# Fake-quantised grouped convolution and dense layer with residual add

A Trainium2 kernel in raw Bass, and a series of changes to it. Each change is traced through the code, then its result is given.

The kernel walks 32 tiles, each holding one channel group of eight samples, and every engine runs its own instruction stream, ordered against the others only by semaphores. The tensor engine convolves high and low parts of x into the two slots of `conv_ps`, transposes the int16 levels of `a_int` into `turn_ps`, and multiplies `a_t` by the quantised kernel `kq` into `dense_ps`. The vector engine computes maxima and scales, rescales the dense result and adds the bias; the scalar engine rounds to levels and copies them out of PSUM; gpsimd forms the low parts and adds x into `o_sb`, which sync loads and stores. The eight blocks of the dense kernel pass through the four slots of `k_int` during the first tiles. Each ring slot is guarded by a count, and the helper `wait` skips any count that is not above zero.

## The reference

~~~python
import numpy as np
import jax
import jax.numpy as jnp
def _softmax(x, axis=-1):
    return jax.nn.softmax(x, axis=axis)
def _gelu(x):
    return jax.nn.gelu(x, approximate=True)
def _silu(x):
    return jax.nn.silu(x)
def _sigmoid(x):
    return jax.nn.sigmoid(x)
def _layernorm(x, axis=-1, eps=1e-05):
    m = jnp.mean(x, axis=axis, keepdims=True)
    v = jnp.var(x, axis=axis, keepdims=True)
    return (x - m) / jnp.sqrt(v + eps)
def _scatter_add(tgt, idx, src, axis=0):
    return tgt.at[idx].add(src)
def _segment_sum(src, seg, n):
    return jax.ops.segment_sum(src, seg, n)
kernel_name = 'mk_adaln_ffn_d1_seqx_r4_39654d'
def setup_inputs(seed: int=0):
    np.random.seed(seed)
    _w = jnp.asarray
    def _rec_inputs():
        import jax
        import jax.numpy as jnp
        _rk = jax.random.key(seed)
        x = -0.000125 + 0.9999 * jax.random.normal(jax.random.fold_in(_rk, 1), (64, 64, 1024), jnp.float32)
        _lenS = 64 - jax.random.randint(jax.random.fold_in(_rk, 7), (64,), 0, max(1, 64 // 4) + 1, jnp.int32)
        _lenS2 = 64 - jax.random.randint(jax.random.fold_in(_rk, 8), (64,), 0, max(1, 64 // 4) + 1, jnp.int32)
        cond_128 = 0.0061147 + 1.02565 * jax.random.normal(jax.random.fold_in(_rk, 11), (64, 128), jnp.float32)
        fside_S_0 = -0.022604 + 0.987366 * jax.random.normal(jax.random.fold_in(_rk, 12), (64,), jnp.float32)
        return (x, cond_128, fside_S_0)
    x, cond_128, fside_S_0 = _rec_inputs()
    def _L0_cond_setup():
        import jax, jax.numpy as jnp
        import numpy as np
        from jax import lax
        N, C_IN, L = (32, 64, 1024)
        C_OUT, K, GROUPS = (64, 9, 4)
        C_DIM, PAD, STRIDE = (128, 4, 1)
        key = jax.random.key(seed)
        k1, k2, k3, k4, k5 = jax.random.split(key, 5)
        x = jax.random.normal(k1, (N, C_IN, L), dtype=jnp.float32)
        c = jax.random.normal(k2, (N, C_DIM), dtype=jnp.float32)
        weight = jax.random.normal(k3, (C_OUT, C_IN // GROUPS, K), dtype=jnp.float32)
        c_weight = jax.random.normal(k4, (C_OUT, C_DIM), dtype=jnp.float32)
        bias = jax.random.normal(k5, (C_OUT,), dtype=jnp.float32)
        return {'x': x, 'c': c, 'weight': weight, 'c_weight': c_weight, 'bias': bias}
    _L0_cond_all = _L0_cond_setup()
    _L0_cond_in = {k: v for k, v in _L0_cond_all.items() if k in ('weight', 'c_weight')}
    del _L0_cond_all
    def _L0_ffn_setup():
        import jax, jax.numpy as jnp
        import numpy as np
        def _fake_quant(x, bits, axis):
            bound = float(2 ** (bits - 1) - 1)
            absmax = jax.lax.stop_gradient(jnp.max(jnp.abs(x), axis=axis, keepdims=True))
            scale = absmax / bound
            scale = jnp.where(scale == 0.0, jnp.ones_like(scale), scale)
            s = x / scale
            clipped = jnp.clip(s, -bound, bound)
            rounded = clipped + jax.lax.stop_gradient(jnp.round(clipped) - clipped)
            return rounded * scale
        key = jax.random.key(seed)
        k1, k2, k3 = jax.random.split(key, 3)
        B, S, D, F = (4, 512, 1024, 1024)
        x = jax.random.normal(k1, (B, S, D), dtype=jnp.float32)
        kernel = jax.random.normal(k2, (D, F), dtype=jnp.float32) / np.sqrt(D)
        bias = jax.random.normal(k3, (F,), dtype=jnp.float32) * 0.01
        return {'x': x, 'kernel': kernel, 'bias': bias}
    _L0_ffn_all = _L0_ffn_setup()
    _L0_ffn_in = {k: v for k, v in _L0_ffn_all.items() if k in ('kernel', 'bias')}
    del _L0_ffn_all
    return {'x': x, 'cond_128': cond_128, 'fside_S_0': fside_S_0, 'L0_cond_weight': _L0_cond_in['weight'], 'L0_cond_c_weight': _L0_cond_in['c_weight'], 'L0_ffn_kernel': _L0_ffn_in['kernel'], 'L0_ffn_bias': _L0_ffn_in['bias']}
def reference(x, cond_128, fside_S_0, L0_cond_weight, L0_cond_c_weight, L0_ffn_kernel, L0_ffn_bias):
    import jax
    import jax.numpy as jnp
    def _L0_cond_ref(x, c, weight, c_weight, bias):
        import jax, jax.numpy as jnp
        import numpy as np
        from jax import lax
        N, C_IN, L = (32, 64, 1024)
        C_OUT, K, GROUPS = (64, 9, 4)
        C_DIM, PAD, STRIDE = (128, 4, 1)
        out = lax.conv_general_dilated(x, weight, window_strides=(STRIDE,), padding=[(PAD, PAD)], dimension_numbers=('NCH', 'OIH', 'NCH'), feature_group_count=GROUPS)
        ctx = jnp.einsum('nd,od->no', c, c_weight)
        out = out + ctx[:, :, None] + bias[None, :, None]
        return out
    def _L0_ffn_ref(x, kernel, bias):
        import jax, jax.numpy as jnp
        import numpy as np
        def _fake_quant(x, bits, axis):
            bound = float(2 ** (bits - 1) - 1)
            absmax = jax.lax.stop_gradient(jnp.max(jnp.abs(x), axis=axis, keepdims=True))
            scale = absmax / bound
            scale = jnp.where(scale == 0.0, jnp.ones_like(scale), scale)
            s = x / scale
            clipped = jnp.clip(s, -bound, bound)
            rounded = clipped + jax.lax.stop_gradient(jnp.round(clipped) - clipped)
            return rounded * scale
        xq = _fake_quant(x, bits=8, axis=-1)
        kq = _fake_quant(kernel, bits=8, axis=0)
        y = jnp.einsum('bsd,df->bsf', xq, kq)
        bq16 = _fake_quant(bias, bits=16, axis=-1)
        y = y + bq16[None, None, :]
        out = _fake_quant(y, bits=8, axis=-1)
        return out
    x = x + _L0_ffn_ref(_L0_cond_ref(x, cond_128, L0_cond_weight, L0_cond_c_weight, fside_S_0), L0_ffn_kernel, L0_ffn_bias)
    return x
_drawn_inputs = setup_inputs
def setup_inputs(seed=0):
    import zlib
    import numpy as np
    out = dict(_drawn_inputs(seed))
    spreads = {}
    factors = {'L0_ffn_bias': 52.705}
    for name, (base, spread) in spreads.items():
        noise = np.random.default_rng([zlib.crc32(name.encode()), seed]).standard_normal(out[name].shape)
        drawn = base * np.exp(spread * noise) if base else spread * noise
        out[name] = jnp.asarray(drawn.astype(out[name].dtype))
    for name, factor in factors.items():
        out[name] = (out[name] * factor).astype(out[name].dtype)
    return out
~~~

## The kernel

This version passes the check below.

~~~python
from contextlib import ExitStack
import concourse.bass as bass
from concourse import mybir
ALU = mybir.AluOpType
ACT = mybir.ActivationFunctionType
F32 = mybir.dt.float32
F32R = mybir.dt.float32r
BF16 = mybir.dt.bfloat16
I16 = mybir.dt.int16
AX_X = mybir.AxisListType.X
P = 128
N, C, L = 64, 64, 1024
GROUPS, TAPS, C_DIM = 4, 9, 128
CG = C // GROUPS
Q = P // CG
BLOCKS = L // Q
WIN = BLOCKS + 1
PAD = TAPS // 2
NS = P // CG
TILES = N // NS * GROUPS
F = 1024
HALF = 512
NH = HALF // BLOCKS
JH = HALF // P
TINY = 2.0 ** -126
LAG = (2, 4)
TAIL = LAG[1] + 1
XWIN, XSPLIT, LEVELS, YRING, ORING, RSRING = 4, 3, 6, 5, 5, 8
KB = F // P
K_INT = 4
ACT_K = (1, 3)
DVE_K = (0, 2, 4, 5, 6, 7)
WARM = 2
LAST = TILES - 1
def build(nc, xw, xr, wt, cond_t, cw_t, cond_bias, ker, bias, out):
    with ExitStack() as ctx:
        def sb(name, shape, dt):
            return ctx.enter_context(nc.sbuf_tensor(name, shape, dt))
        def ps(name, shape, dt=F32):
            return ctx.enter_context(nc.psum_tensor(name, shape, dt))
        def sem(name):
            return ctx.enter_context(nc.semaphore(name))
        ident = sb("ident", [P, P], F32)
        ident_b = sb("ident_b", [P, P], BF16)
        ones = sb("ones", [P, P], F32)
        mask = sb("mask", [P, NS], F32)
        same = sb("same", [P, CG], F32)
        same_b = sb("same_b", [P, Q, CG], F32)
        warm = sb("warm", [P, 2], F32)
        select = sb("select", [P, N], F32R)
        w_raw = sb("w_raw", [P, 2, Q, GROUPS, CG], F32)
        w_hi = sb("w_hi", [P, 2, GROUPS, Q, CG], F32R)
        w_lo = sb("w_lo", [P, 2, GROUPS, Q, CG], F32R)
        condt = sb("condt", [C_DIM, N], F32)
        cond2 = sb("cond2", [C_DIM, 2, N], F32)
        cwt = sb("cwt", [C_DIM, C], F32)
        cbias = sb("cbias", [1, C], F32)
        ctx_r = sb("ctx_r", [P, C], F32R)
        ctx2 = sb("ctx2", [P, GROUPS, Q, CG], F32R)
        k_raw = sb("k_raw", [P, KB, Q * P], F32)
        k_max = sb("k_max", [P, KB], F32)
        k_scale = sb("k_scale", [P, KB], F32)
        k_inv = sb("k_inv", [P, KB], F32)
        k_int = sb("k_int", [P, K_INT, Q * P], I16)
        k_scale_b = sb("k_scale_b", [P, F], F32)
        kq = sb("kq", [P, Q, F], BF16)
        b_row = sb("b_row", [P, F], F32)
        b_stat = sb("b_stat", [P, 4], F32)
        b_int = sb("b_int", [P, F], I16)
        bq = sb("bq", [P, F], F32)
        xwin = sb("xwin", [P, XWIN, NS * WIN], F32)
        x_hi = sb("x_hi", [P, XSPLIT, NS, WIN], F32R)
        x_lo = sb("x_lo", [P, XSPLIT, NS, WIN], F32R)
        col_max = sb("col_max", [P, 2, NS, Q], F32)
        scale8 = sb("scale8", [P, 2, NS], F32)
        inv8 = sb("inv8", [P, 2, NS], F32)
        picked = sb("picked", [P, 2, NS], F32)
        row_scale = sb("row_scale", [P, RSRING], F32)
        a_int = sb("a_int", [P, 2, NS * BLOCKS], I16)
        a_t = sb("a_t", [P, LEVELS, Q, NS, CG], BF16)
        y = sb("y", [P, YRING, F], F32)
        y_max = sb("y_max", [P, 2], F32)
        y_scale = sb("y_scale", [P, 2], F32)
        y_inv = sb("y_inv", [P, 2], F32)
        y_int = sb("y_int", [P, 2, F], I16)
        o_sb = sb("o_sb", [P, ORING, F], F32)
        conv_ps = ps("conv_ps", [P, 2, 2, HALF])
        dense_ps = ps("dense_ps", [P, 2, HALF])
        small_ps = ps("small_ps", [P, HALF])
        spread_ps = small_ps[:, 0:NS * Q]
        cmax_ps = small_ps[:, NS * Q:NS * Q + NS]
        rmax_ps = small_ps[:, NS * Q + NS:NS * Q + 2 * NS]
        turn_ps = ps("turn_ps", [P, NS, P], I16)
        s = {name: sem(name) for name in (
            "cond_in", "b_in", "ones_made", "ident_made", "ident_b_made", "warm_made",
            "mask_made", "same_made", "same_b_made", "select_made", "cond_made", "ctx_mm",
            "ctx_rounded", "ctx_made", "w_hi_made", "w_lo_made",
            "k_max_made", "k_scale_made", "k_inv_made", "k_rounded_dve", "k_rounded_act",
            "k_turned", "k_taken", "b_max_made", "b_scale_made", "b_inv_made",
            "b_rounded", "b_made",
            "hi_made", "lo_made", "conv_made", "col_max_made", "col_max_masked",
            "max_spread", "row_max_made", "scale_made", "picked_made", "inv_made", "a_rounded", "a_turned",
            "a_made", "dense_made0", "dense_made1", "scaled0", "scaled1", "biased0", "biased1",
            "y_max_made", "y_scale_made", "y_inv_made", "y_rounded", "y_dequantised", "o_made", "last_rounded", "last_made")}
        w_in = [sem(f"w_in{i}") for i in range(2)]
        xwin_in = [sem(f"xwin_in{i}") for i in range(XWIN)]
        k_in = [sem(f"k_in{i}") for i in range(KB // 2)]
        x_in = [sem(f"x_in{i}") for i in range(ORING)]
        stored = [sem(f"stored{i}") for i in range(ORING)]
        def conv_cols(at):
            return conv_ps[:, at].rearrange("p h (n b) -> p (h n) b", b=BLOCKS)
        block = ctx.enter_context(nc.Block())
        def wait(eng, name, value):
            if value > 0:
                eng.wait_ge(s[name] if isinstance(name, str) else name, value)
        def there(t):
            return 0 <= t < TILES
        def half(h):
            return slice(h * HALF, (h + 1) * HALF)
        def nth(t, ring):
            return 16 * (t // ring + 1)
        def k_bank(user):
            return dense_ps[:, user % 2 if user < 5 else 1, :]
        K_USERS = (0, 1, 2, 3, "scale0", 4, 5, 6, 7, "scale1")
        def k_taken_of(what):
            return K_USERS.index(what) + 1 if what in K_USERS else 0
        @block.sync
        def _(sp):
            def load_k(pair):
                sp.dma_start(k_raw[:, 2 * pair:2 * pair + 2, :],
                             ker[2 * pair:2 * pair + 2].rearrange("f p d -> p f d")
                             ).then_inc(k_in[pair], 16)
            def load_xwin(t):
                wait(sp, "lo_made", t - XWIN + 1)
                sp.dma_start(xwin[:, t % XWIN, :], xw[t]).then_inc(xwin_in[t % XWIN], 16)
            for ch in range(2):
                sp.dma_start(w_raw[:, ch].rearrange("p q g o -> p (q g o)"), wt[ch]
                             ).then_inc(w_in[ch], 16)
            load_xwin(0)
            load_k(0)
            load_k(1)
            load_xwin(1)
            load_k(2)
            load_k(3)
            load_xwin(2)
            sp.dma_start(b_row[:], bias.partition_broadcast(P)).then_inc(s["b_in"], 16)
            load_xwin(3)
            def load_x(t):
                at = t % ORING
                if t >= ORING:
                    sp.wait_ge(stored[at], nth(t - ORING, ORING))
                sp.dma_start(o_sb[:, at, :], xr[t]).then_inc(x_in[at], 16)
            def store(t):
                sp.wait_ge(s["o_made"], t + 1)
                sp.dma_start(out[t], o_sb[:, t % ORING, :]).then_inc(stored[t % ORING], 16)
            def store_last():
                for h in range(2):
                    sp.wait_ge(s["last_made"], h + 1)
                    sp.dma_start(out[LAST][:, half(h)], o_sb[:, LAST % ORING, half(h)]
                                 ).then_inc(stored[LAST % ORING], 16)
            for k in range(1, TILES + TAIL + 1):
                if XWIN <= k + XWIN - 1 < TILES:
                    load_xwin(k + XWIN - 1)
                if there(k - TAIL + 2):
                    load_x(k - TAIL + 2)
                if 0 <= k - TAIL - 1 < LAST:
                    store(k - TAIL - 1)
            store_last()
            for at in range(ORING):
                sp.wait_ge(stored[at], nth(LAST - (LAST - at) % ORING, ORING)
                           + 16 * (at == LAST % ORING))
        @block.gpsimd
        def _(pool):
            pool.memset(ones[:], 1.0).then_inc(s["ones_made"], 1)
            pool.wait_ge(s["ones_made"], 1)
            pool.affine_select(out=ident[:], in_=ones[:], compare_op=ALU.is_equal, fill=0.0,
                               base=0, pattern=[[-1, P]], channel_multiplier=1
                               ).then_inc(s["ident_made"], 1)
            def split_w(ch):
                pool.wait_ge(s["w_hi_made"], ch + 1)
                pool.tensor_tensor(w_lo[:, ch], w_raw[:, ch].rearrange("p q g o -> p g q o"),
                                   w_hi[:, ch].bitcast(F32), ALU.subtract
                                   ).then_inc(s["w_lo_made"], 1)
            def split(t):
                wait(pool, "hi_made", t + 1)
                wait(pool, "conv_made", t - XSPLIT + 1)
                at = t % XSPLIT
                pool.tensor_tensor(x_lo[:, at].rearrange("p n b -> p (n b)"),
                                   xwin[:, t % XWIN, :],
                                   x_hi[:, at].bitcast(F32).rearrange("p n b -> p (n b)"),
                                   ALU.subtract).then_inc(s["lo_made"], 1)
            def add_x(t):
                at = t % ORING
                wait(pool, "y_dequantised", t + 1)
                pool.wait_ge(x_in[at], nth(t, ORING))
                pool.tensor_tensor(o_sb[:, at, :], y[:, t % YRING, :], o_sb[:, at, :], ALU.add
                                   ).then_inc(s["o_made"], 1)
            for ch in range(2):
                split_w(ch)
            for t in range(2):
                split(t)
            for k in range(TILES + TAIL):
                if there(k + 2):
                    split(k + 2)
                if 0 <= k - TAIL < LAST:
                    add_x(k - TAIL)
        @block.scalar
        def _(act):
            act.dma_start(condt[:], cond_t).then_inc(s["cond_in"], 16)
            act.dma_start(cwt[:], cw_t).then_inc(s["cond_in"], 16)
            act.dma_start(cbias[:], cond_bias.unsqueeze(0)).then_inc(s["cond_in"], 16)
            act.wait_ge(s["ones_made"], 1)
            act.activation(warm[:], ones[:, 0:2], ACT.Copy, scale=ones[:, 2:3]
                           ).then_inc(s["warm_made"], 1)
            act.wait_ge(s["ident_made"], 1)
            act.copy(ident_b[:], ident[:]).then_inc(s["ident_b_made"], 1)
            for part in range(2):
                rows = slice(part * N, (part + 1) * N)
                act.copy(select[rows, :], ident[rows, rows]).then_inc(s["select_made"], 1)
            act.wait_ge(s["cond_in"], 48)
            act.copy(cond2[:], condt[:].unsqueeze(1).to_broadcast([C_DIM, 2, N])
                     ).then_inc(s["cond_made"], 1)
            for ch in range(2):
                act.wait_ge(w_in[ch], 16)
                act.copy(w_hi[:, ch], w_raw[:, ch].rearrange("p q g o -> p g q o")
                         ).then_inc(s["w_hi_made"], 1)
            def round_x(t):
                wait(act, xwin_in[t % XWIN], nth(t, XWIN))
                wait(act, "conv_made", t - XSPLIT + 1)
                wait(act, "lo_made", t - XSPLIT + 1)
                act.copy(x_hi[:, t % XSPLIT].rearrange("p n b -> p (n b)"),
                         xwin[:, t % XWIN, :]).then_inc(s["hi_made"], 1)
            def k_round(fb):
                act.wait_ge(s["k_inv_made"], fb // 2 + 1)
                act.activation(k_int[:, fb % K_INT], k_raw[:, fb, :], ACT.Copy,
                               scale=k_inv[:, fb:fb + 1]).then_inc(s["k_rounded_act"], 1)
            def k_take(user):
                act.wait_ge(s["k_turned"], user + 1)
                what = K_USERS[user]
                if what in ("scale0", "scale1"):
                    ins = act.copy(k_scale_b[:, half(int(what[-1]))], k_bank(user))
                else:
                    ins = act.copy(kq[:, :, what * P:(what + 1) * P],
                                   k_bank(user).bitcast(I16).rearrange("b (q f) -> b q f", q=Q))
                ins.then_inc(s["k_taken"], 1)
            def bias_levels():
                act.wait_ge(s["b_inv_made"], 1)
                act.activation(b_int[:], b_row[:], ACT.Copy, scale=b_stat[:, 2:3]
                               ).then_inc(s["b_rounded"], 1)
                act.wait_ge(s["b_rounded"], 1)
                act.activation(bq[:], b_int[:], ACT.Copy, scale=b_stat[:, 1:2]
                               ).then_inc(s["b_made"], 1)
            def take_levels(t):
                wait(act, "a_turned", t + 1)
                wait(act, "dense_made0", t - LEVELS + 1)
                wait(act, "dense_made1", t - LEVELS + 1)
                act.copy(a_t[:, t % LEVELS].rearrange("b q j o -> b j q o"),
                         turn_ps[:].rearrange("b j (q o) -> b j q o", q=Q)
                         ).then_inc(s["a_made"], 1)
            def round_levels(t):
                at = t % 2
                wait(act, "inv_made", t + 1)
                wait(act, "a_turned", t - 1)
                for n in range(NS):
                    ins = act.activation(a_int[:, at, n * BLOCKS:(n + 1) * BLOCKS],
                                         conv_cols(at)[:, n, :], ACT.Copy,
                                         scale=inv8[:, at, n:n + 1])
                ins.then_inc(s["a_rounded"], 1)
            def quantise(t):
                wait(act, "y_inv_made", t + 1)
                wait(act, "y_dequantised", t - 1)
                act.activation(y_int[:, t % 2], y[:, t % YRING, :], ACT.Copy,
                               scale=y_inv[:, t % 2:t % 2 + 1]).then_inc(s["y_rounded"], 1)
                wait(act, "y_rounded", t + 1)
                act.activation(y[:, t % YRING, :], y_int[:, t % 2], ACT.Copy,
                               scale=y_scale[:, t % 2:t % 2 + 1]).then_inc(s["y_dequantised"], 1)
            def quantise_last():
                at = LAST % 2
                wait(act, "y_inv_made", LAST + 1)
                wait(act, "y_dequantised", LAST - 1)
                for h in range(2):
                    act.activation(y_int[:, at, half(h)], y[:, LAST % YRING, half(h)], ACT.Copy,
                                   scale=y_inv[:, at:at + 1]).then_inc(s["last_rounded"], 1)
            round_x(0)
            k_round(1)
            k_take(0)
            k_take(1)
            round_x(1)
            for k in range(TILES + TAIL - 1):
                if k == 2:
                    take_levels(1)
                    k_take(5)
                    k_take(6)
                    round_x(4)
                    bias_levels()
                elif k == 3:
                    k_take(7)
                    k_take(8)
                    take_levels(2)
                    round_x(5)
                else:
                    if k == 4:
                        k_take(9)
                    if there(k - 1):
                        take_levels(k - 1)
                    if there(k + 2):
                        round_x(k + 2)
                if k == 0:
                    k_round(3)
                    k_take(2)
                    k_take(3)
                    k_take(4)
                if there(k - TAIL):
                    quantise(k - TAIL)
                if there(k):
                    round_levels(k)
            quantise_last()
        @block.tensor
        def _(pe):
            def warm_up():
                for i in range(WARM):
                    pe.matmul(dense_ps[:, 1, :].rearrange("p (i f) -> p i f", f=P), ident[:],
                              ident[:].unsqueeze(1).to_broadcast([P, JH, P]),
                              start=True, stop=True)
            pe.wait_ge(s["ident_made"], 1)
            warm_up()
            pe.wait_ge(s["cond_made"], 1)
            pe.matmul(small_ps[:, 0:C], cond2[:].rearrange("d p n -> d (p n)"), cwt[:],
                      start=True, stop=False)
            pe.matmul(small_ps[:, 0:C], ones[0:1, :], cbias[:], start=False, stop=True
                      ).then_inc(s["ctx_mm"], 1)
            warm_up()
            def conv(t):
                at, g, n0 = t % 2, t % GROUPS, t // GROUPS * NS
                x_at = t % XSPLIT
                wait(pe, "a_rounded", t - 1)
                wait(pe, "hi_made", t + 1)
                for hs in range(2):
                    ns = slice(n0 + hs * NH, n0 + (hs + 1) * NH)
                    mm = pe.matmul(
                        conv_ps[:, at, hs, :].rearrange("p (n b) -> p n b", n=NH),
                        ctx2[:, g].rearrange("k q o -> k (q o)"),
                        select[:, ns].unsqueeze(2).to_broadcast([P, NH, BLOCKS]),
                        start=True, stop=False, skip_group_check=True)
                for x, w in ((x_hi, w_hi), (x_hi, w_lo), (x_lo, w_hi)):
                    if x is x_lo:
                        wait(pe, "lo_made", t + 1)
                    for ch in range(2):
                        for hs in range(2):
                            mm = pe.matmul(
                                conv_ps[:, at, hs, :].rearrange("p (n b) -> p n b", n=NH),
                                w[:, ch, g].rearrange("p q o -> p (q o)"),
                                x[:, x_at, hs * NH:(hs + 1) * NH, ch:ch + BLOCKS],
                                start=False, stop=False, skip_group_check=True)
                mm.then_inc(s["conv_made"], 1)
            def spread_max(t):
                wait(pe, "col_max_masked", t + 1)
                if t == 0:
                    pe.wait_ge(s["same_b_made"], 1)
                pe.matmul(spread_ps, same_b[:].rearrange("p q o -> p (q o)"),
                          col_max[:, t % 2].rearrange("p n q -> p (n q)"),
                          start=True, stop=True).then_inc(s["max_spread"], 1)
            def turn_levels(t):
                wait(pe, "a_rounded", t + 1)
                wait(pe, "a_made", t)
                for j in range(NS):
                    mm = pe.transpose(turn_ps[:, j, :].bitcast(BF16),
                                      a_int[:, t % 2, j * BLOCKS:(j + 1) * BLOCKS].bitcast(BF16),
                                      ident_b[:])
                mm.then_inc(s["a_turned"], 1)
            def dense(t, h):
                wait(pe, "a_made", t + 1)
                wait(pe, f"biased{h}", t)
                if t == 0:
                    pe.wait_ge(s["k_taken"], k_taken_of(f"scale{h}"))
                for q in range(Q):
                    mm = pe.matmul(dense_ps[:, h, :],
                                   a_t[:, t % LEVELS, q].rearrange("b j o -> b (j o)"),
                                   kq[:, q, half(h)], start=(q == 0), stop=(q == Q - 1))
                mm.then_inc(s[f"dense_made{h}"], 1)
            def k_turn(user):
                wait(pe, "k_taken", user if user > 5 else user - 1)
                what = K_USERS[user]
                if what in ("scale0", "scale1"):
                    h = int(what[-1])
                    pe.wait_ge(s["k_inv_made"], 2 * (h + 1))
                    for j in range(JH):
                        f = h * JH + j
                        mm = pe.matmul(k_bank(user)[:, j * P:(j + 1) * P],
                                       k_scale[:, f:f + 1].to_broadcast([P, P]), ident[:],
                                       start=True, stop=True)
                else:
                    if what in ACT_K:
                        pe.wait_ge(s["k_rounded_act"], ACT_K.index(what) + 1)
                    else:
                        pe.wait_ge(s["k_rounded_dve"], DVE_K.index(what) + 1)
                    for q in range(Q):
                        mm = pe.transpose(
                            k_bank(user).bitcast(BF16)[:, q * P:(q + 1) * P],
                            k_int[:, what % K_INT, q * P:(q + 1) * P].bitcast(BF16), ident_b[:])
                mm.then_inc(s["k_turned"], 1)
            pe.wait_ge(s["ident_b_made"], 1)
            pe.wait_ge(s["w_lo_made"], 2)
            pe.wait_ge(s["select_made"], 2)
            pe.wait_ge(s["ctx_made"], 2)
            def k_turns(first, last):
                for user in range(first, last + 1):
                    k_turn(user)
            for k in range(TILES + LAG[1]):
                if k == 4:
                    k_turn(9)
                if there(k):
                    conv(k)
                if k == 0:
                    k_turns(0, 1)
                if k == 1:
                    k_turns(2, 4)
                if k == 3:
                    k_turns(7, 8)
                if k in (2, 3, TILES):
                    dense(k - LAG[0], 0)
                    if k == TILES:
                        dense(k - LAG[1], 1)
                    turn_levels(k - 1)
                    if k == 2:
                        k_turns(5, 6)
                    if there(k):
                        spread_max(k)
                elif k == 1:
                    spread_max(k)
                    turn_levels(k - 1)
                else:
                    if there(k - 1):
                        turn_levels(k - 1)
                    if there(k - LAG[0]):
                        dense(k - LAG[0], 0)
                    if there(k):
                        spread_max(k)
                    if there(k - LAG[1]):
                        dense(k - LAG[1], 1)
        @block.vector
        def _(dve):
            dve.wait_ge(s["ident_made"], 1)
            dve.tensor_reduce(mask[:], ident[:].rearrange("p (q o) -> p q o", q=Q), AX_X, ALU.add
                              ).then_inc(s["mask_made"], 1)
            dve.tensor_reduce(same[:], ident[:].rearrange("p (q o) -> p o q", q=Q), AX_X, ALU.add
                              ).then_inc(s["same_made"], 1)
            dve.wait_ge(s["same_made"], 1)
            dve.tensor_copy(same_b[:], same[:].unsqueeze(1).to_broadcast([P, Q, CG])
                            ).then_inc(s["same_b_made"], 1)
            dve.wait_ge(s["ctx_mm"], 1)
            dve.tensor_copy(ctx_r[:], small_ps[:, 0:C]).then_inc(s["ctx_rounded"], 1)
            dve.wait_ge(s["ctx_rounded"], 1)
            dve.tensor_copy(ctx2[0:N], ctx_r[0:N].bitcast(F32).rearrange("k (g o) -> k g o", g=GROUPS)
                            .unsqueeze(2).to_broadcast([N, GROUPS, Q, CG])
                            ).then_inc(s["ctx_made"], 1)
            dve.tensor_tensor(
                ctx2[N:P],
                small_ps[N:P, 0:C].rearrange("k (g o) -> k g o", g=GROUPS)
                .unsqueeze(2).to_broadcast([N, GROUPS, Q, CG]),
                ctx_r[N:P].bitcast(F32).rearrange("k (g o) -> k g o", g=GROUPS)
                .unsqueeze(2).to_broadcast([N, GROUPS, Q, CG]), ALU.subtract
                ).then_inc(s["ctx_made"], 1)
            def k_levels(pair):
                fs = slice(2 * pair, 2 * pair + 2)
                dve.wait_ge(k_in[pair], 16)
                dve.tensor_reduce(k_max[:, fs], k_raw[:, fs, :], AX_X, ALU.max,
                                  apply_absolute_value=True).then_inc(s["k_max_made"], 1)
                dve.wait_ge(s["k_max_made"], pair + 1)
                dve.tensor_scalar(k_scale[:, fs], k_max[:, fs], 1.0 / 127, TINY, ALU.mult,
                                  ALU.max).then_inc(s["k_scale_made"], 1)
                dve.wait_ge(s["k_scale_made"], pair + 1)
                dve.reciprocal(k_inv[:, fs], k_scale[:, fs]).then_inc(s["k_inv_made"], 1)
                dve.wait_ge(s["k_inv_made"], pair + 1)
                for fb in (2 * pair, 2 * pair + 1):
                    if fb in DVE_K:
                        wait(dve, "k_taken", k_taken_of(fb - K_INT))
                        dve.tensor_scalar(k_int[:, fb % K_INT], k_raw[:, fb, :],
                                          k_inv[:, fb:fb + 1], None, ALU.mult
                                          ).then_inc(s["k_rounded_dve"], 1)
            def bias_scale():
                dve.wait_ge(s["b_in"], 16)
                dve.tensor_reduce(b_stat[:, 0:1], b_row[:], AX_X, ALU.max,
                                  apply_absolute_value=True).then_inc(s["b_max_made"], 1)
                dve.wait_ge(s["b_max_made"], 1)
                dve.tensor_scalar(b_stat[:, 1:2], b_stat[:, 0:1], 1.0 / 32767, TINY, ALU.mult,
                                  ALU.max).then_inc(s["b_scale_made"], 1)
                dve.wait_ge(s["b_scale_made"], 1)
                dve.reciprocal(b_stat[:, 2:3], b_stat[:, 1:2]).then_inc(s["b_inv_made"], 1)
            def scale_half(t, h):
                wait(dve, f"dense_made{h}", t + 1)
                dve.scalar_tensor_tensor(out=dense_ps[:, h, :], in0=dense_ps[:, h, :],
                                         scalar=row_scale[:, t % RSRING:t % RSRING + 1],
                                         in1=k_scale_b[:, half(h)],
                                         op0=ALU.mult, op1=ALU.mult).then_inc(s[f"scaled{h}"], 1)
            def add_bias(t, h):
                wait(dve, f"scaled{h}", t + 1)
                wait(dve, "b_made", 1)
                wait(dve, "o_made", t - YRING + 1)
                dve.tensor_tensor(y[:, t % YRING, half(h)], dense_ps[:, h, :], bq[:, half(h)],
                                  ALU.add).then_inc(s[f"biased{h}"], 1)
            def column_max(t):
                wait(dve, "conv_made", t + 1)
                dve.tensor_reduce(cmax_ps,
                                  conv_ps[:, t % 2].rearrange("p h (n b) -> p (h n) b", b=BLOCKS),
                                  AX_X, ALU.max, apply_absolute_value=True
                                  ).then_inc(s["col_max_made"], 1)
                wait(dve, "col_max_made", t + 1)
                wait(dve, "max_spread", t - 1)
                if t == 0:
                    dve.wait_ge(s["mask_made"], 1)
                dve.tensor_tensor(col_max[:, t % 2], cmax_ps.unsqueeze(2).to_broadcast([P, NS, Q]),
                                  mask[:].unsqueeze(1).to_broadcast([P, NS, Q]), ALU.mult
                                  ).then_inc(s["col_max_masked"], 1)
            def levels(t):
                at, r_at = t % 2, t % RSRING
                wait(dve, "max_spread", t + 1)
                dve.tensor_reduce(rmax_ps, spread_ps.rearrange("p (n q) -> p n q", q=Q),
                                  AX_X, ALU.max).then_inc(s["row_max_made"], 1)
                wait(dve, "row_max_made", t + 1)
                dve.tensor_scalar(scale8[:, at], rmax_ps, 1.0 / 127, TINY, ALU.mult,
                                  ALU.max).then_inc(s["scale_made"], 1)
                wait(dve, "scaled1", t - RSRING + 1)
                dve.tensor_tensor_reduce(out=picked[:, at], in0=rmax_ps, in1=mask[:],
                                         scale=1.0 / 127, scalar=0.0, op0=ALU.mult, op1=ALU.add,
                                         accum_out=row_scale[:, r_at:r_at + 1]
                                         ).then_inc(s["picked_made"], 1)
                wait(dve, "scale_made", t + 1)
                dve.reciprocal(inv8[:, at], scale8[:, at]).then_inc(s["inv_made"], 1)
            def out_scale(t):
                at = slice(t % 2, t % 2 + 1)
                wait(dve, "biased0", t + 1)
                wait(dve, "biased1", t + 1)
                dve.tensor_reduce(y_max[:, at], y[:, t % YRING, :], AX_X, ALU.max,
                                  apply_absolute_value=True).then_inc(s["y_max_made"], 1)
                wait(dve, "y_max_made", t + 1)
                wait(dve, "y_dequantised", t - 1)
                dve.tensor_scalar(y_scale[:, at], y_max[:, at], 1.0 / 127, TINY, ALU.mult,
                                  ALU.max).then_inc(s["y_scale_made"], 1)
                wait(dve, "y_scale_made", t + 1)
                dve.reciprocal(y_inv[:, at], y_scale[:, at]).then_inc(s["y_inv_made"], 1)
            def add_x_last():
                at, o_at = LAST % 2, LAST % ORING
                dve.wait_ge(x_in[o_at], nth(LAST, ORING))
                for h in range(2):
                    dve.wait_ge(s["last_rounded"], h + 1)
                    dve.scalar_tensor_tensor(out=o_sb[:, o_at, half(h)], in0=y_int[:, at, half(h)],
                                             scalar=y_scale[:, at:at + 1],
                                             in1=o_sb[:, o_at, half(h)],
                                             op0=ALU.mult, op1=ALU.add
                                             ).then_inc(s["last_made"], 1)
            k_levels(0)
            for k in range(TILES + TAIL):
                if there(k):
                    column_max(k)
                if k < 3:
                    k_levels(1 + k)
                if there(k - TAIL):
                    out_scale(k - TAIL)
                if there(k - LAG[0]):
                    scale_half(k - LAG[0], 0)
                if there(k):
                    levels(k)
                if k == 1:
                    bias_scale()
                if there(k - LAG[0]):
                    add_bias(k - LAG[0], 0)
                if there(k - LAG[1]):
                    scale_half(k - LAG[1], 1)
                    add_bias(k - LAG[1], 1)
            add_x_last()
def kernel(x, cond_128, fside_S_0, L0_cond_weight, L0_cond_c_weight, L0_ffn_kernel, L0_ffn_bias):
    import numpy as np
    import concourse.bacc as bacc
    from concourse.bass_utils import run_bass_kernel_spmd
    x = np.asarray(x).reshape(N // NS, NS, GROUPS, CG, L)
    padded = np.pad(x, ((0, 0),) * 4 + ((PAD, PAD),))
    windows = padded.reshape(N // NS, NS, GROUPS, CG, WIN, Q)[..., ::-1].transpose(0, 2, 5, 3, 1, 4)
    taps = np.asarray(L0_cond_weight).reshape(GROUPS, CG, CG, TAPS)[..., ::-1].transpose(2, 3, 0, 1)
    taps = np.pad(taps.reshape(CG, TAPS, C), ((0, 0), (Q - 1, Q - 1), (0, 0)))
    toeplitz = np.stack([np.stack([taps[:, Q * (1 - ch) + u:Q * (1 - ch) + u + Q]
                                   for u in range(Q)]) for ch in range(2)])
    turned = np.asarray(L0_ffn_kernel).reshape(P, Q, KB, P).transpose(2, 3, 1, 0)
    arrays = {
        "x_windows": windows.reshape(TILES, P, NS * WIN),
        "x_rows": x.transpose(0, 2, 1, 3, 4).reshape(TILES, P, L),
        "taps": toeplitz.reshape(2, P, Q * C),
        "cond_t": np.asarray(cond_128).T,
        "c_weight_t": np.asarray(L0_cond_c_weight).T,
        "cond_bias": np.asarray(fside_S_0),
        "ffn_kernel": turned.reshape(KB, P, Q * P),
        "ffn_bias": np.asarray(L0_ffn_bias),
    }
    arrays = {k: np.ascontiguousarray(v) for k, v in arrays.items()}
    nc = bacc.Bacc("TRN2", target_bir_lowering=False, num_devices=1)
    args = [nc.dram_tensor(k, v.shape, mybir.dt.from_np(v.dtype), kind="ExternalInput").ap()
            for k, v in arrays.items()]
    out = nc.dram_tensor("out", (TILES, P, F), F32, kind="ExternalOutput").ap()
    build(nc, *args, out)
    got = run_bass_kernel_spmd(nc, [arrays], core_ids=[0]).results[0]["out"]
    return np.ascontiguousarray(got.reshape(N // NS, GROUPS, NS, CG, F).transpose(0, 2, 1, 3, 4)
                                ).reshape(N, C, F)
~~~

## The check

Each version is built for the chip and then run in the instruction-level simulator with its race detector on. The run must end, and the outputs must be finite and agree with the reference within bounds. A version can fail by a data race (a PSUM bank conflict among them), a semaphore race, a deadlock, NaN or inf, wrong values, a read of memory that it has not written, or a refusal by the build. The simulator fills memory that was never written with NaN and refuses most reads of bytes that still belong to an earlier tile.

## Change 1, to the kernel above

~~~diff
--- before.py
+++ after.py
@@ -99,7 +99,7 @@
             "k_turned", "k_taken", "b_max_made", "b_scale_made", "b_inv_made",
             "b_rounded", "b_made",
             "hi_made", "lo_made", "conv_made", "col_max_made", "col_max_masked",
-            "max_spread", "row_max_made", "scale_made", "picked_made", "inv_made", "a_rounded", "a_turned",
+            "max_spread", "row_max_made", "scale_made", "picked_made", "inv_made", "a_rounded", "a_rounded_dve", "a_turned",
             "a_made", "dense_made0", "dense_made1", "scaled0", "scaled1", "biased0", "biased1",
             "y_max_made", "y_scale_made", "y_inv_made", "y_rounded", "y_dequantised", "o_made", "last_rounded", "last_made")}
         w_in = [sem(f"w_in{i}") for i in range(2)]
@@ -333,6 +333,7 @@
             def conv(t):
                 at, g, n0 = t % 2, t % GROUPS, t // GROUPS * NS
                 x_at = t % XSPLIT
+                wait(pe, "a_rounded_dve", t - 1)
                 wait(pe, "a_rounded", t - 1)
                 wait(pe, "hi_made", t + 1)
                 for hs in range(2):
@@ -361,6 +362,7 @@
                           col_max[:, t % 2].rearrange("p n q -> p (n q)"),
                           start=True, stop=True).then_inc(s["max_spread"], 1)
             def turn_levels(t):
+                wait(pe, "a_rounded_dve", t + 1)
                 wait(pe, "a_rounded", t + 1)
                 wait(pe, "a_made", t)
                 for j in range(NS):
@@ -527,6 +529,14 @@
                                          ).then_inc(s["picked_made"], 1)
                 wait(dve, "scale_made", t + 1)
                 dve.reciprocal(inv8[:, at], scale8[:, at]).then_inc(s["inv_made"], 1)
+                wait(dve, "inv_made", t + 1)
+                wait(dve, "a_turned", t - 1)
+                half_n = NS // 2
+                dve.tensor_tensor(a_int[:, at, 0:HALF].rearrange("p (n b) -> p n b", b=BLOCKS),
+                                  conv_cols(at)[:, 0:half_n, :],
+                                  inv8[:, at, 0:half_n].unsqueeze(2)
+                                  .to_broadcast([P, half_n, BLOCKS]), ALU.mult
+                                  ).then_inc(s["a_rounded_dve"], 1)
             def out_scale(t):
                 at = slice(t % 2, t % 2 + 1)
                 wait(dve, "biased0", t + 1)
~~~

The change adds to `levels` a `dve.tensor_tensor` that writes the first half of `a_int` from `conv_ps` and `inv8`, and makes `conv` and `turn_levels` wait on the new semaphore `a_rounded_dve`. Two things are to be checked: whether the writes of `a_int[:, at, 0:HALF]` by `levels` and `round_levels` are ordered against each other, and whether the `a_turned` count that `levels` awaits is always reachable.

`round_levels` keeps `for n in range(NS):`, so with `NS` at 8 and `BLOCKS` at 128 its first four activations write columns 0 to 511 of `a_int[:, at]`, the columns of the new `dve.tensor_tensor`. Both sides await `inv_made` at `t + 1` and `a_turned` at `t - 1`, while `a_rounded` and `a_rounded_dve` are awaited only by the tensor engine. The two writes are unordered.

`conv_cols(at)[:, 0:half_n, :]` is 512 fp32 values, one 2048-byte bank of `conv_ps`, and the activations for n from 0 to 3 read that bank on all 128 partitions. At t = 0 one `inv_made` increment releases both engines. The Trainium skill's page "PSUM — Partial Sum Buffer" counts even two reads of one bank and quadrant as a collision, with wrong data on a chip. An instruction reads before it writes, so this is met before the `a_int` fault.

`levels(t)` awaits `max_spread` at `t + 1` before `a_turned`, and `spread_max(t)` stands behind `turn_levels(t - 2)` on the tensor engine. That count is reached; the shared bank is the failure.

Verdict: it fails with a data race.

Result: the version failed with a data race.

~~~text
PsumBankConflict: PSUM bank conflict (core 0): Activation READ(conv_ps) and the earlier DVE READ(conv_ps) both use PSUM bank 0, partitions 0-31, and nothing orders them: the earlier instruction is DVE instruction #22 and engine Activation is only synchronized with DVE instructions through #21. Two engines may not access one 2048-byte PSUM bank within the same 32-partition quadrant at the same time, reads included and whether or not their bytes overlap (here partitions 0-127 on DVE and 0-127 on Activation): the bank is one single-ported RAM per partition and the hardware does not arbitrate. On trn2 the NEFF runs to completion and NRT reports TRAINIUM_NC_ERROR_TYPE_PSUM_COLLISION (NRT_EXEC_COMPLETED_WITH_ERR, code 1004), a colliding read can return corrupted data and a colliding Activation or DVE write is mostly dropped; measured for every pairing of a PE write, an Activation read or write and a DVE read or write in one block, clean across quadrants and across banks. Order the two with a semaphore wait, or put them on different banks. (neuron-cc's scheduler fences such pairs, in a pass concourse does not run; Tile serializes the accesses to each PSUM bank.)
[cut]
~~~

## Change 2, to the kernel above

~~~diff
--- before.py
+++ after.py
@@ -99,7 +99,7 @@
             "k_turned", "k_taken", "b_max_made", "b_scale_made", "b_inv_made",
             "b_rounded", "b_made",
             "hi_made", "lo_made", "conv_made", "col_max_made", "col_max_masked",
-            "max_spread", "row_max_made", "scale_made", "picked_made", "inv_made", "a_rounded", "a_turned",
+            "max_spread", "row_max_made", "scale_made", "picked_made", "inv_made", "a_rounded", "a_rounded_dve", "a_turned",
             "a_made", "dense_made0", "dense_made1", "scaled0", "scaled1", "biased0", "biased1",
             "y_max_made", "y_scale_made", "y_inv_made", "y_rounded", "y_dequantised", "o_made", "last_rounded", "last_made")}
         w_in = [sem(f"w_in{i}") for i in range(2)]
@@ -261,7 +261,7 @@
                 at = t % 2
                 wait(act, "inv_made", t + 1)
                 wait(act, "a_turned", t - 1)
-                for n in range(NS):
+                for n in range(NS // 2, NS):
                     ins = act.activation(a_int[:, at, n * BLOCKS:(n + 1) * BLOCKS],
                                          conv_cols(at)[:, n, :], ACT.Copy,
                                          scale=inv8[:, at, n:n + 1])
@@ -333,6 +333,7 @@
             def conv(t):
                 at, g, n0 = t % 2, t % GROUPS, t // GROUPS * NS
                 x_at = t % XSPLIT
+                wait(pe, "a_rounded_dve", t - 1)
                 wait(pe, "a_rounded", t - 1)
                 wait(pe, "hi_made", t + 1)
                 for hs in range(2):
@@ -527,6 +528,14 @@
                                          ).then_inc(s["picked_made"], 1)
                 wait(dve, "scale_made", t + 1)
                 dve.reciprocal(inv8[:, at], scale8[:, at]).then_inc(s["inv_made"], 1)
+                wait(dve, "inv_made", t + 1)
+                wait(dve, "a_turned", t - 1)
+                half_n = NS // 2
+                dve.tensor_tensor(a_int[:, at, 0:HALF].rearrange("p (n b) -> p n b", b=BLOCKS),
+                                  conv_cols(at)[:, 0:half_n, :],
+                                  inv8[:, at, 0:half_n].unsqueeze(2)
+                                  .to_broadcast([P, half_n, BLOCKS]), ALU.mult
+                                  ).then_inc(s["a_rounded_dve"], 1)
             def out_scale(t):
                 at = slice(t % 2, t % 2 + 1)
                 wait(dve, "biased0", t + 1)
~~~

The change moves rounding of the first `NS // 2` samples of `a_int` from `round_levels` to a `dve.tensor_tensor` in `levels`, signalled by `a_rounded_dve`, on which `conv` waits. Two things are to be checked: whether `conv` overwrites `conv_ps` only after both engines have read it, and whether `turn_levels` transposes `a_int[:, at, 0:HALF]` only after `levels` has written it.

`conv(t)` writes `conv_ps[:, t % 2]`, last used by tile t - 2. `levels(t - 2)` reads half 0 there and makes increment t - 1 of `a_rounded_dve`; `round_levels(t - 2)` reads n from 4 to 7, half 1, and makes increment t - 1 of `a_rounded`. `conv(t)` awaits both at `t - 1`, so both engines have read before the overwrite.

`turn_levels(t)` transposes eight blocks, and j from 0 to 3 are the columns that the vector engine writes. It awaits `a_rounded` at `t + 1` and `a_made` at `t`. `round_levels(t)` awaits `inv_made`, which the reciprocal increments in front of the `dve.tensor_tensor`, so `a_rounded` covers the vector queue only as far as the reciprocal.

For t = 0, trip `k == 1` issues `spread_max(1)` first, and its `col_max_masked` count of 2 lies behind `levels(0)` on the vector queue. In trip 2 `conv(2)` awaits `a_rounded_dve` at 1, which is tile 0, and `turn_levels(1)` precedes `spread_max(2)`. The read of `a_int[:, 1, 0:HALF]` is not ordered after the write by `levels(1)`.

Verdict: it fails with a data race.

Result: the version failed with a data race.

~~~text
RaceCondition: Single-core race (core 0)
READ(a_int) without proper synchronization with prior op WRITE(a_int) which is DVE instruction #35, but this READ is only synchronized with DVE instructions through #34.
Prior Instruction I-2839 : DVE TensorTensor wait:S[inv_made]>=2 out=[dt.int16@a_int_set+1024:[[2048, 128], [1, 512]]] in=[dt.float32@conv_ps_set+1024:[[2048, 128], [1, 512]], dt.float32@inv8_set+8:[[16, 128], [1, 4], [0, 128]]] op=AluOpType.mult  update:S[a_rounded_dve]++1
Current Instruction I-1208 :  PE Matmult wait:S[a_made]>=1 out=[dt.bfloat16@turn_ps_set:[[1024, 128], [1, 128]]] in=[dt.bfloat16@ident_b_set:[[128, 128], [1, 128]], dt.bfloat16@a_int_set+1024:[[2048, 128], [1, 128]]] start_tensor_calc=True stop_tensor_calc=True is_transpose=True tile_size=(128, 128) tile_position=(0, 0) 
~~~

## Change 3, to the kernel above

~~~diff
--- before.py
+++ after.py
@@ -286,50 +286,32 @@
             k_take(0)
             k_take(1)
             round_x(1)
-            for k in range(TILES + TAIL - 1):
+            k_round(3)
+            k_take(2)
+            k_take(3)
+            k_take(4)
+            for k in range(TILES + TAIL):
+                if there(k - 1):
+                    take_levels(k - 1)
+                if there(k + 2):
+                    round_x(k + 2)
+                if k < 2:
+                    k_round(5 + 2 * k)
+                    k_take(5 + 2 * k)
+                    k_take(6 + 2 * k)
                 if k == 2:
-                    take_levels(1)
-                    k_take(5)
-                    k_take(6)
-                    round_x(4)
+                    k_take(9)
+                if k == 2:
                     bias_levels()
-                elif k == 3:
-                    k_take(7)
-                    k_take(8)
-                    take_levels(2)
-                    round_x(5)
-                else:
-                    if k == 4:
-                        k_take(9)
-                    if there(k - 1):
-                        take_levels(k - 1)
-                    if there(k + 2):
-                        round_x(k + 2)
-                if k == 0:
-                    k_round(3)
-                    k_take(2)
-                    k_take(3)
-                    k_take(4)
                 if there(k - TAIL):
                     quantise(k - TAIL)
-                if there(k):
-                    round_levels(k)
-            quantise_last()
         @block.tensor
         def _(pe):
-            def warm_up():
-                for i in range(WARM):
-                    pe.matmul(dense_ps[:, 1, :].rearrange("p (i f) -> p i f", f=P), ident[:],
-                              ident[:].unsqueeze(1).to_broadcast([P, JH, P]),
-                              start=True, stop=True)
-            pe.wait_ge(s["ident_made"], 1)
-            warm_up()
             pe.wait_ge(s["cond_made"], 1)
             pe.matmul(small_ps[:, 0:C], cond2[:].rearrange("d p n -> d (p n)"), cwt[:],
                       start=True, stop=False)
             pe.matmul(small_ps[:, 0:C], ones[0:1, :], cbias[:], start=False, stop=True
                       ).then_inc(s["ctx_mm"], 1)
-            warm_up()
             def conv(t):
                 at, g, n0 = t % 2, t % GROUPS, t // GROUPS * NS
                 x_at = t % XSPLIT
@@ -370,9 +352,9 @@
                 mm.then_inc(s["a_turned"], 1)
             def dense(t, h):
                 wait(pe, "a_made", t + 1)
-                wait(pe, f"biased{h}", t)
+                wait(pe, f"scaled{h}", t)
                 if t == 0:
-                    pe.wait_ge(s["k_taken"], k_taken_of(f"scale{h}"))
+                    pe.wait_ge(s["k_taken"], len(K_USERS) - 1 + h)
                 for q in range(Q):
                     mm = pe.matmul(dense_ps[:, h, :],
                                    a_t[:, t % LEVELS, q].rearrange("b j o -> b (j o)"),
~~~

The change reorders the scalar engine's loop, drops its `round_levels` and `quantise_last` calls and the `warm_up` matmuls, and has `dense` wait on `scaled{h}` and, for half 0, a different `k_taken` count. Two things are to be checked: whether every `a_rounded` count awaited by `conv` and `turn_levels` is reached, and whether `dense` overwrites `dense_ps` only after `add_bias` has read the previous tile.

`round_levels` holds the only increment of `a_rounded`, and the diff deletes its one call. `conv(0)` and `conv(1)` ask for counts below 1 and pass, but `turn_levels(0)` in trip `k == 1` asks for 1 and stalls for good. `dense(t, 0)` awaits `scaled0` at t, which `scale_half(t - 1, 0)` increments before `add_bias(t - 1, 0)` reads the bank, so that overwrite is unordered too; `dense(1, 0)` stands behind the stall and is never issued.

`conv(1)` and `k_turns(2, 4)` precede `turn_levels(0)`, so the scalar engine passes `k_take(4)` and in trip 0 calls `k_round(5)`, which writes `k_int[:, 1]` once `k_inv_made` is 3. `DVE_K` still lists 5, so `k_levels(2)` in the vector engine's trip 1 writes `k_int[:, 1]` behind that same increment, once `k_taken` is 2.

That count comes from `k_take(1)`, in front of `k_round(5)` on the scalar queue, and `k_round(5)` awaits no count that follows the vector write. The two writes of `k_int` race, and both are free to run while the tensor engine is stuck.

Verdict: it fails with a data race.

Result: the version failed with a data race.

~~~text
RaceCondition: Single-core race (core 0)
WRITE(k_int) without proper synchronization with prior op WRITE(k_int) which is Activation instruction #21, but this WRITE is only synchronized with Activation instructions through #15.
Prior Instruction I-482 : ACT Activation wait:S[k_inv_made]>=3 out=[dt.int16@k_int_set+1024:[[4096, 128], [1, 1024]]] in=[dt.float32@k_raw_set+5120:[[8192, 128], [1, 1024]], 0, dt.float32@k_inv_set+5:[[8, 128], [1, 1]], 0] func=ActivationFunctionType.Copy  update:S[k_rounded_act]++1
[cut]
~~~

## Change 4, to the kernel above

~~~diff
--- before.py
+++ after.py
@@ -99,7 +99,7 @@
             "k_turned", "k_taken", "b_max_made", "b_scale_made", "b_inv_made",
             "b_rounded", "b_made",
             "hi_made", "lo_made", "conv_made", "col_max_made", "col_max_masked",
-            "max_spread", "row_max_made", "scale_made", "picked_made", "inv_made", "a_rounded", "a_turned",
+            "max_spread", "row_max_made", "scale_made", "picked_made", "inv_made", "a_rounded", "a_rounded_dve", "a_turned",
             "a_made", "dense_made0", "dense_made1", "scaled0", "scaled1", "biased0", "biased1",
             "y_max_made", "y_scale_made", "y_inv_made", "y_rounded", "y_dequantised", "o_made", "last_rounded", "last_made")}
         w_in = [sem(f"w_in{i}") for i in range(2)]
@@ -261,7 +261,7 @@
                 at = t % 2
                 wait(act, "inv_made", t + 1)
                 wait(act, "a_turned", t - 1)
-                for n in range(NS):
+                for n in range(NS // 2, NS):
                     ins = act.activation(a_int[:, at, n * BLOCKS:(n + 1) * BLOCKS],
                                          conv_cols(at)[:, n, :], ACT.Copy,
                                          scale=inv8[:, at, n:n + 1])
@@ -333,6 +333,7 @@
             def conv(t):
                 at, g, n0 = t % 2, t % GROUPS, t // GROUPS * NS
                 x_at = t % XSPLIT
+                wait(pe, "a_rounded_dve", t - 1)
                 wait(pe, "a_rounded", t - 1)
                 wait(pe, "hi_made", t + 1)
                 for hs in range(2):
@@ -361,6 +362,7 @@
                           col_max[:, t % 2].rearrange("p n q -> p (n q)"),
                           start=True, stop=True).then_inc(s["max_spread"], 1)
             def turn_levels(t):
+                wait(pe, "a_rounded_dve", t + 1)
                 wait(pe, "a_rounded", t + 1)
                 wait(pe, "a_made", t)
                 for j in range(NS):
@@ -527,6 +529,14 @@
                                          ).then_inc(s["picked_made"], 1)
                 wait(dve, "scale_made", t + 1)
                 dve.reciprocal(inv8[:, at], scale8[:, at]).then_inc(s["inv_made"], 1)
+                wait(dve, "inv_made", t + 1)
+                wait(dve, "a_turned", t - 1)
+                half_n = NS // 2
+                dve.tensor_tensor(a_int[:, at, 0:HALF].rearrange("p (n b) -> p n b", b=BLOCKS),
+                                  conv_cols(at)[:, 0:half_n, :],
+                                  inv8[:, at, 0:half_n].unsqueeze(2)
+                                  .to_broadcast([P, half_n, BLOCKS]), ALU.mult
+                                  ).then_inc(s["a_rounded_dve"], 1)
             def out_scale(t):
                 at = slice(t % 2, t % 2 + 1)
                 wait(dve, "biased0", t + 1)
~~~

The change splits the rounding into `a_int` between `round_levels` and a new `dve.tensor_tensor` in `levels`, and makes `conv` and `turn_levels` wait on both `a_rounded` and `a_rounded_dve`. Two things are to be checked: whether the `a_turned` wait in `levels` closes no cycle with the tensor engine's waits, and whether both halves of `a_int` are complete before `turn_levels` reads them.

`levels(t)` first awaits `max_spread` at `t + 1`, made by `spread_max(t)` in the tensor engine's trip t. `turn_levels(t - 2)`, which brings `a_turned` to `t - 1`, is issued in trip t - 1. The Trainium skill's page "TensorE: Matmul & The Clock Gate" states that matmuls complete in program order, so the second count is there with the first. `turn_levels(t - 2)` itself awaits `levels(t - 2)`, `round_levels(t - 2)` and `take_levels(t - 3)`, and `conv(t)` awaits tile t - 2. Each is work of an earlier trip, so no cycle closes. `levels` makes 32 increments of `a_rounded_dve`, and the largest wait is 32.

`levels` writes columns 0 to 511 of `a_int[:, at]`. `round_levels` writes n from 4 to 7, columns 512 to 1023, and increments `a_rounded` on the last of four activations in a strict FIFO queue. `turn_levels(t)` awaits both at `t + 1`, so both halves are complete. The two engines read different halves of `conv_ps[:, at]`, each 512 fp32 values and one 2 KiB bank, so their reads do not collide.

Verdict: it passes the check.

Result: the version passed the check.

## Change 5, to the kernel above

~~~diff
--- before.py
+++ after.py
@@ -232,6 +232,7 @@
                          xwin[:, t % XWIN, :]).then_inc(s["hi_made"], 1)
             def k_round(fb):
                 act.wait_ge(s["k_inv_made"], fb // 2 + 1)
+                wait(act, "k_taken", k_taken_of(fb - K_INT))
                 act.activation(k_int[:, fb % K_INT], k_raw[:, fb, :], ACT.Copy,
                                scale=k_inv[:, fb:fb + 1]).then_inc(s["k_rounded_act"], 1)
             def k_take(user):
@@ -257,79 +258,48 @@
                 act.copy(a_t[:, t % LEVELS].rearrange("b q j o -> b j q o"),
                          turn_ps[:].rearrange("b j (q o) -> b j q o", q=Q)
                          ).then_inc(s["a_made"], 1)
-            def round_levels(t):
-                at = t % 2
-                wait(act, "inv_made", t + 1)
-                wait(act, "a_turned", t - 1)
-                for n in range(NS):
-                    ins = act.activation(a_int[:, at, n * BLOCKS:(n + 1) * BLOCKS],
-                                         conv_cols(at)[:, n, :], ACT.Copy,
-                                         scale=inv8[:, at, n:n + 1])
-                ins.then_inc(s["a_rounded"], 1)
             def quantise(t):
+                at, o_at = t % 2, t % ORING
                 wait(act, "y_inv_made", t + 1)
                 wait(act, "y_dequantised", t - 1)
-                act.activation(y_int[:, t % 2], y[:, t % YRING, :], ACT.Copy,
-                               scale=y_inv[:, t % 2:t % 2 + 1]).then_inc(s["y_rounded"], 1)
+                act.activation(y_int[:, at], y[:, t % YRING, :], ACT.Copy,
+                               scale=y_inv[:, at:at + 1]).then_inc(s["y_rounded"], 1)
+                if t >= ORING:
+                    act.wait_ge(stored[o_at], nth(t - ORING, ORING))
                 wait(act, "y_rounded", t + 1)
-                act.activation(y[:, t % YRING, :], y_int[:, t % 2], ACT.Copy,
-                               scale=y_scale[:, t % 2:t % 2 + 1]).then_inc(s["y_dequantised"], 1)
-            def quantise_last():
-                at = LAST % 2
-                wait(act, "y_inv_made", LAST + 1)
-                wait(act, "y_dequantised", LAST - 1)
-                for h in range(2):
-                    act.activation(y_int[:, at, half(h)], y[:, LAST % YRING, half(h)], ACT.Copy,
-                                   scale=y_inv[:, at:at + 1]).then_inc(s["last_rounded"], 1)
+                act.activation(o_sb[:, o_at, :], y_int[:, at], ACT.Copy,
+                               scale=y_scale[:, at:at + 1]).then_inc(s["y_dequantised"], 1)
             round_x(0)
             k_round(1)
             k_take(0)
             k_take(1)
             round_x(1)
-            for k in range(TILES + TAIL - 1):
+            k_round(3)
+            k_take(2)
+            k_take(3)
+            k_take(4)
+            for k in range(TILES + TAIL):
+                if there(k - 1):
+                    take_levels(k - 1)
+                if there(k + 2):
+                    round_x(k + 2)
+                if k < 2:
+                    k_round(5 + 2 * k)
+                    k_take(5 + 2 * k)
+                    k_take(6 + 2 * k)
                 if k == 2:
-                    take_levels(1)
-                    k_take(5)
-                    k_take(6)
-                    round_x(4)
+                    k_take(9)
+                if k == 2:
                     bias_levels()
-                elif k == 3:
-                    k_take(7)
-                    k_take(8)
-                    take_levels(2)
-                    round_x(5)
-                else:
-                    if k == 4:
-                        k_take(9)
-                    if there(k - 1):
-                        take_levels(k - 1)
-                    if there(k + 2):
-                        round_x(k + 2)
-                if k == 0:
-                    k_round(3)
-                    k_take(2)
-                    k_take(3)
-                    k_take(4)
                 if there(k - TAIL):
                     quantise(k - TAIL)
-                if there(k):
-                    round_levels(k)
-            quantise_last()
         @block.tensor
         def _(pe):
-            def warm_up():
-                for i in range(WARM):
-                    pe.matmul(dense_ps[:, 1, :].rearrange("p (i f) -> p i f", f=P), ident[:],
-                              ident[:].unsqueeze(1).to_broadcast([P, JH, P]),
-                              start=True, stop=True)
-            pe.wait_ge(s["ident_made"], 1)
-            warm_up()
             pe.wait_ge(s["cond_made"], 1)
             pe.matmul(small_ps[:, 0:C], cond2[:].rearrange("d p n -> d (p n)"), cwt[:],
                       start=True, stop=False)
             pe.matmul(small_ps[:, 0:C], ones[0:1, :], cbias[:], start=False, stop=True
                       ).then_inc(s["ctx_mm"], 1)
-            warm_up()
             def conv(t):
                 at, g, n0 = t % 2, t % GROUPS, t // GROUPS * NS
                 x_at = t % XSPLIT
~~~

The change removes `round_levels`, `quantise_last` and `warm_up`, reorders the scalar engine's loop, adds a `k_taken` wait to `k_round`, and makes `quantise` write dequantised values into `o_sb`. Two things are to be checked: whether the writes of `o_sb` by `quantise` agree with its uses in `load_x` and `add_x`, and whether every `a_rounded` count awaited by `conv` and `turn_levels` is reached.

`quantise(t)` now writes `o_sb[:, o_at, :]` once `stored[o_at]` shows tile t - 5 stored, and `load_x(t)` fills the same slot from `xr[t]` under the same count. `add_x(t)` still adds `y[:, t % YRING, :]`, which now keeps its unrounded values. The two writes of `o_sb` are unordered and the sum is wrong.

`a_rounded` loses its only increment with `round_levels`, and `turn_levels(0)` in trip `k == 1` awaits 1, so the tensor engine stalls there. `quantise(0)` depends on `dense(0, 0)` of trip 2, behind that stall, so the `o_sb` fault is not reached.

`conv(1)` and `k_turns(2, 4)` precede `turn_levels(0)`, so the scalar engine passes `k_take(4)` and calls `k_round(5)` in trip 0. It writes `k_int[:, 1]` when `k_inv_made` is 3 and `k_taken` is `k_taken_of(1)`, 2. `DVE_K` also holds 5, so `k_levels(2)` in the vector engine's trip 1 writes `k_int[:, 1]` under the same two counts. `k_take(1)` supplies the 2 in front of `k_round(5)`, so neither count orders one write against the other, and they race.

Verdict: it fails with a data race.

Result: the version failed with a data race.

~~~text
RaceCondition: Single-core race (core 0)
WRITE(k_int) without proper synchronization with prior op WRITE(k_int) which is Activation instruction #21, but this WRITE is only synchronized with Activation instructions through #15.
Prior Instruction I-483 : ACT Activation wait:S[k_taken]>=2 out=[dt.int16@k_int_set+1024:[[4096, 128], [1, 1024]]] in=[dt.float32@k_raw_set+5120:[[8192, 128], [1, 1024]], 0, dt.float32@k_inv_set+5:[[8, 128], [1, 1]], 0] func=ActivationFunctionType.Copy  update:S[k_rounded_act]++1
[cut]
~~~
